# A change to a kernel

A Trainium2 kernel in raw Bass. Each change is traced through the code before it is run; then its result is given, and at the end why.

## The inputs

From the reference program:

~~~python
kernel_name = 'mk_adaln_ffn_d2_seqx_r8_7a10b1'
~~~

The reference program's inputs, by name, type and shape:

~~~text
x: float32 [128, 32, 128]
cond_8: float32 [128, 8]
L0_cond_W_base: float32 [128, 128]
L0_cond_b_base: float32 [128]
L0_cond_As: float32 [8, 16, 128]
L0_cond_Bs: float32 [8, 128, 16]
L0_ffn_weight: float32 [128, 128]
L0_ffn_gamma: float32 [128]
L0_ffn_beta: float32 [128]
L1_cond_skill_gate: float32 [8, 128, 512]
L1_cond_skill_up: float32 [8, 128, 512]
L1_cond_skill_down: float32 [8, 512, 128]
L1_cond_shared_gate: float32 [128, 512]
L1_cond_shared_up: float32 [128, 512]
L1_cond_shared_down: float32 [512, 128]
L1_ffn_w_gate: float32 [384, 128]
L1_ffn_w_up: float32 [384, 128]
L1_ffn_w_down: float32 [128, 384]
~~~

## The kernel

This version passes the check below. Parts that the changes do not touch are left out, as marked.

~~~python
from contextlib import ExitStack
import concourse.bass as bass
from concourse import mybir
F32 = mybir.dt.float32
F32R = mybir.dt.float32r
BF16 = mybir.dt.bfloat16
I32 = mybir.dt.int32
I16 = mybir.dt.int16
U16 = mybir.dt.uint16
U32 = mybir.dt.uint32
ALU = mybir.AluOpType
ACT = mybir.ActivationFunctionType
X = mybir.AxisListType.X
ADD, SUB, MUL = ALU.add, ALU.subtract, ALU.mult
RMAX = bass.bass_isa.ReduceOp.max
T = 32
E = 8
NT = 70
NSLOT = 288
CH = 18
RM = 12582912.0
EARLY = 3
class Queue:
    def __init__(self, sem):
        self.sem, self.n, self.items = sem, 0, []
    def do(self, fn, *waits, sig=True):
        self.n += bool(sig)
        self.items.append((waits, fn, self.sem if sig else None, 1))
        return (self.sem, self.n)
    def dma(self, fn, sem, count, *waits):
        self.items.append((waits, fn, sem, 16))
        return (sem, 16 * count)
    def wait(self, *waits):
        self.items.append((waits, None, None, 0))
    def emit(self, eng):
        seen = {}
        for waits, fn, sem, by in self.items:
            for s, v in waits:
                if v > seen.get(s.name, 0):
                    eng.wait_ge(s, v)
                    seen[s.name] = v
            if fn is not None:
                ins = fn(eng)
                if sem is not None:
                    ins.then_inc(sem, by)
def program(nc, x, cond, Wb, bb, As, Bs, fw, gamma, beta, sg, su, sd, hg, hu, hd, wg, wu, wd, out):
    ctx = ExitStack()
    with ctx:
        base = 16512
        off = [base]
        def at(name, shape, dt, o=None):
            n = 2 if dt in (BF16, I16, U16) else 4
            for d in shape[1:]:
                n *= d
            n = (n + 31) // 32 * 32
            if o is None:
                o = off[0]
                off[0] += n
            assert o + n <= 229344, (name, o + n)
            return nc.alloc_sbuf_tensor_at(name, shape, dt, offset=o)
        def sem(name):
            return ctx.enter_context(nc.semaphore(name))
        ps = ctx.enter_context(nc.psum_tensor("ps", [128, 4096], F32))
        bank = [ps[:, 512 * i:512 * i + 512] for i in range(8)]
        X1h = at("X1h", [128, T, 128], F32R)
        X1l = at("X1l", [128, T, 128], F32R)
        identF = at("identF", [128, 128], F32)
        identR = at("identR", [128, 128], F32R)
        WQ = at("WQ", [128, 9, 128], F32)
        Pm = at("Pm", [128, NSLOT], F32R)
        S = at("S", [128, 192], F32)
        S4 = at("S4", [128, 48], F32)
        etI = at("etI", [1, 72], I32)
        sidx = at("sidx", [128, 8], U32)
        R1 = off[0]
        WMh = [at(f"WMh{m}", [128, E * 512], F32R) for m in range(2)]
        WMl = [at(f"WMl{m}", [128, E * 512], F32R) for m in range(2)]
        WD = at("WD", [128, 2, E * 512], F32R)
        RB = off[0]
# ... lines 80 to 96 left out
        tern = at("tern", [128, 128], BF16)
        qT = at("qT", [128, T * 128], BF16, RB + 32768)
        o = RB + 16384
        wbr = at("wbr", [128, 128], F32, o)
        asr = at("asr", [128, 128], F32, o + 512)
# ... lines 102 to 111 left out
        tmpP = at("tmpP", [128, NSLOT], F32, o + 4224)
        ioi = at("ioi", [128, NSLOT], I32, o + 5376)
        etF = at("etF", [1, 72], F32, o + 6528)
        ST = at("ST", [128, 2, 52], F32, o + 7168)
        o = RB
        XW = CH * 128
        xg = [[at("xgh0", [128, XW], F32R, o + 40960), at("xgh1", [128, XW], F32R, o)],
# ... lines 119 to 125 left out
        SHh = [at(f"SHh{m}", [128, 512], F32R, o + 59392 + 2048 * m) for m in range(2)]
        SHl = [at(f"SHl{m}", [128, 512], F32R, o + 63488 + 2048 * m) for m in range(2)]
        SD = at("SD", [128, 2, 512], F32R, o + 67584)
        C = at("C", [128, T, 128], F32, R1)
        G0 = at("G0", [128, T, 128], F32, R1 + 16384)
        G1 = at("G1", [128, T, 128], F32, R1 + 32768)
        HSh = at("HSh", [128, 2, 4, 512], F32R, R1 + 49152)
        HSl = at("HSl", [128, 2, 4, 512], F32R, R1 + 65536)
        HbS = at("HbS", [128, 4, 512], F32, R1 + 81920)
        XCh = at("XCh", [128, 4096], F32R, R1 + 16384)
        XCl = at("XCl", [128, 4096], F32R, R1 + 32768)
        U = at("U", [128, 3, 4096], F32, R1 + 49152)
        G = at("G", [128, 3, 4096], F32, RB)
        WFh = at("WFh", [128, 6, 128], F32R, RB + 49152)
        WFl = at("WFl", [128, 6, 128], F32R, RB + 52224)
        WFd = at("WFd", [128, 3, 2, 128], F32R, RB + 55296)
        ob = at("ob", [128, 4, 512], F32, RB + 58368)
        tS = at("tS", [128, 4, 1024], F32, R1)
        C_i = at("C_i", [128, 4096], I16, RB + 40960)
        U_i = at("U_i", [128, 3 * 4096], I16, R1 + 49152)
        G_i = at("G_i", [128, 3 * 4096], I16, R1 + 16384)
        t_i = at("t_i", [128, 4, 1024], U16, R1 + 40960)
        UF = at("UF", [128, 6, 1024], F32, R1 + 73728)
        O_i = at("O_i", [128, 3, 4096], I16, R1 + 49152)
        Oh = at("Oh", [128, 3, 4096], F32R, RB)
        Ol = at("Ol", [128, 3, 4096], F32R, R1)
        yscr = nc.dram_tensor("yscr", (4 * NT, 4096), F32, kind="Internal").ap()
        pe, act, dve, pool, sp = (Queue(sem(n)) for n in ("s_pe", "s_act", "s_dve", "s_pool", "s_sp"))
        def tr(o_, i_, id_):
            return lambda e: e.transpose(o_, i_, id_)
        def mm(o_, l, r, start, stop):
            return lambda e: e.matmul(o_, l, r, start=start, stop=stop, skip_group_check=True)
        def cp(o_, i_):
            return lambda e: e.tensor_copy(o_, i_)
        def acp(o_, i_, func=ACT.Copy, **kw):
            return lambda e: e.activation(o_, i_, func, **kw)
        def tt(o_, a, b, op):
            return lambda e: e.tensor_tensor(o_, a, b, op)
        def ts(o_, a, s1, s2, op0, op1=ALU.bypass):
            return lambda e: e.tensor_scalar(o_, a, s1, s2, op0, op1)
        def stt(o_, a, s, b, op0, op1):
            return lambda e: e.scalar_tensor_tensor(out=o_, in0=a, scalar=s, in1=b, op0=op0, op1=op1)
        def red(o_, i_, op, absv=False):
            return lambda e: e.tensor_reduce(o_, i_, X, op, apply_absolute_value=absv)
        def split(src, hi, lo, *waits, free=()):
            a = act.do(acp(hi, src), *waits, *free)
            return a, dve.do(tt(lo, src, hi.bitcast(F32), SUB), a, *waits, *free)
        s_in = [sem(f"s_in{i}") for i in range(8)]
        s_stg = [sem(f"s_stg{i}") for i in range(4)]
        l_x, l_stg, stg_free = [], {}, {}
        def load_w(n):
            e_, m, b = n // 3, n % 3, n % 4
            src = (sg, su, sd)[m][e_]
            dst = stg[:, b, :]
            if m == 2:
                src, dst = src.rearrange("(c p) h -> p c h", p=128), dst.rearrange("p (c h) -> p c h", c=4)
            l_stg[n] = sp.dma(lambda e: e.dma_start(dst, src), s_stg[b], n // 4 + 1, *opt(stg_free, n - 4))
        def opt(d, k):
            return (d[k],) if k in d else ()
        l_cond = act.dma(lambda e: e.dma_start(S[:, 0:8], cond), s_in[0], 1)
        act.dma(lambda e: e.dma_start(asr[:, :], As.rearrange("e r c -> (e r) c")), s_in[1], 1)
        act.dma(lambda e: e.dma_start(bsr[:, :].rearrange("o (e r) -> o e r", e=E), Bs.rearrange("e o r -> o e r")), s_in[1], 2)
        l_w0 = act.dma(lambda e: e.dma_start(wbr[:, :], Wb), s_in[1], 3)
        def load_x(j):
            k = sem(f"s_x{j}")
            l_x.append(sp.dma(lambda e, j=j: e.dma_start(xin[:, 8 * j:8 * j + 8, :], x[:, 8 * j:8 * j + 8, :]), k, 1))
        load_x(0)
        load_w(0)
        load_w(1)
        load_x(1)
        sp.dma(lambda e: e.dma_start(fwr[:, :], fw), s_in[2], 1)
        sp.dma(lambda e: e.dma_start(S[:, 143:144], bb.rearrange("(n a) -> n a", a=1)), s_in[2], 2)
        load_x(2)
        sp.dma(lambda e: e.dma_start(S[:, 8:9], gamma.rearrange("(n a) -> n a", a=1)), s_in[2], 3)
        l_fw = sp.dma(lambda e: e.dma_start(S[:, 9:10], beta.rearrange("(n a) -> n a", a=1)), s_in[2], 4)
        load_x(3)
        load_w(2)
        load_w(3)
        pool.do(lambda e: e.memset(identF[:, :], 0.0))
        pool.do(lambda e: e.memset(ones[:, :], 1.0))
        k_io8 = pool.do(lambda e: e.iota(ioi[:, :], pattern=[[1, NSLOT]], base=0, channel_multiplier=0))
        k0 = pool.do(lambda e: e.memset(tri[:, :], 1.0))
        k_id = pool.do(lambda e: e.affine_select(out=identF[:, :], in_=identF[:, :], compare_op=ALU.not_equal, fill=1.0,
                                                 base=0, pattern=[[-1, 128]], channel_multiplier=1), k0)
        k_tri = pool.do(lambda e: e.affine_select(out=tri[:, :], in_=tri[:, :], compare_op=ALU.is_gt, fill=0.0,
                                                  base=0, pattern=[[1, 128]], channel_multiplier=-1), k0)
        nw = 0
        def split_w(count):
            nonlocal nw
            for n in range(nw, min(nw + count, 3 * E)):
                e_, m, b = n // 3, n % 3, n % 4
                ws = slice(512 * e_, 512 * e_ + 512)
                hi, lo = ((WMh[m][:, ws], WMl[m][:, ws]) if m < 2 else (WD[:, 0, ws], WD[:, 1, ws]))
                if n % 3 == 2 and n > 4:
                    a = pool.do(ts(hi, stg[:, b, :], 1.0, 0.0, MUL, ADD), l_stg[n])
                else:
                    a = act.do(acp(hi, stg[:, b, :]), l_stg[n])
                stg_free[n] = pool.do(tt(lo, stg[:, b, :], hi.bitcast(F32), SUB), a)
                if n + 4 < 3 * E:
                    load_w(n + 4)
# ... lines 226 to 314 left out
        def fill(k=1):
            for _ in range(k):
                next(routing, None)
        d_rm = dve.do(lambda e: e.memset(S4[:, 36:37], RM))
        RMC = S4[:, 36:37]
# ... lines 320 to 323 left out
        p_ = pe.do(tr(bank[7][:, 256:384], bsr[:, :], identF[:, :]))
        d_ws, a_ws = None, {}
        small = ((WbTh, WbTl), (AsTh, AsTl), (BTh, BTl))
        for i, (h_, l_) in enumerate(small):
            a_ws[i] = act.do(acp(h_[:, :], bank[7][:, 128 * i:128 * i + 128]), p_)
        fill(1)
        for i, (h_, l_) in enumerate(small):
# ... lines 331 to 334 left out
        def root(v, a):
            d_ = dve.do(lambda e: e.reciprocal(v[:, 36:40], v[:, 44:48]), a)
            yield
            d_ = dve.do(tt(v[:, 28:32], v[:, 36:40], v[:, 36:40], MUL), d_)
            yield
            d_ = dve.do(tt(v[:, 28:32], v[:, 28:32], v[:, 40:44], MUL), d_)
            yield
            d_ = dve.do(ts(v[:, 28:32], v[:, 28:32], -0.5, 1.5, MUL, ADD), d_)
            yield
            d_ = dve.do(tt(v[:, 44:48], v[:, 28:32], v[:, 36:40], MUL), d_)
            yield
            tok["st"] = dve.do(stt(v[:, 48:52], v[:, 24:28], -0.5, v[:, 44:48], MUL, MUL), d_)
        none = iter(())
        for n in range(13):
# ... lines 349 to 364 left out
            if 0 <= j < 8:
                a_zs[j] = act.do(acp(zs[:, :], AZ, ACT.Identity, bias=S[:, 143:144]), p_z[j], l_fw, *opt(p_n, j - 1))
                Z = A2[j % 2]
# ... lines 368 to 443 left out
        d_ = dve.do(red(S[:, 180:181], S[:, 184:192], ALU.max), d_red[7])
        def allmax(src, dst, d_):
            return pool.do(lambda e: e.partition_all_reduce(dst, src, 128, RMAX), d_)
        k_ = allmax(S[:, 180:181], S[:, 181:182], d_)
        d_ = dve.do(ts(S[:, 182:183], S[:, 181:182], 1e-8, 1.0 / 127, ALU.max, MUL), k_)
# ... lines 449 to 455 left out
        def quant(j):
            c = slice(512 * j, 512 * j + 512)
            a_q[j] = act.do(acp(xnT[:, c], xnT[:, c], ACT.Identity, scale=S[:, 183:184], bias=RMC), d_sa, d_rm)
            d_qt[j] = dve.do(ts(qT[:, c], xnT[:, c], RM, None, SUB), a_q[j], *lastA)
        def product(j):
            c = slice(512 * j, 512 * j + 512)
            for t in range(4):
                p_ = pe.do(mm(bank[j % 4][:, 128 * t:128 * t + 128], qT[:, c][:, 128 * t:128 * t + 128], tern[:, :],
                              True, True), d_qt[j], *opt(d_q, j - 4), sig=(t == 3))
            p_q[j] = p_
        def add_x(j):
            xj = xin[:, 4 * j:4 * j + 4, :].rearrange("p t c -> p (t c)")
            xh = X1h[:, 4 * j:4 * j + 4, :].rearrange("p t c -> p (t c)")
            xl = X1l[:, 4 * j:4 * j + 4, :].rearrange("p t c -> p (t c)")
            d_q[j] = dve.do(stt(xj, bank[j % 4], S[:, 180:181], xj, MUL, ADD), p_q[j])
            x_h[j] = act.do(acp(xh, xj), d_q[j])
            x_l[j] = pool.do(tt(xl, xj, xh.bitcast(F32), SUB), x_h[j])
        def early(j, part):
            nonlocal bx
            k = 4 + bx % 4
# ... lines 476 to 486 left out
        def expert_of(i):
            def ld(e):
                reg[i] = e.value_load(etI[0:1, i:i + 1], min_val=0, max_val=7 * 512)
            pe.items.append(((d_et,), ld, None, 0))
# ... lines 491 to 517 left out
            def wide(c):
                return c.rearrange("p (q a) -> p q a", a=1).broadcast_to([128, 36, 32])
# ... lines 520 to 530 left out
        BG, BU, BT, BY, BX = (bank[0], bank[1]), (bank[2], bank[3]), (bank[4], bank[5]), bank[6], bank[7]
# ... lines 532 to 576 left out
        def turn(i):
            b = i % 2
            for q in range(4):
                p_ = pe.do(tr(BT[b][:, 128 * q:128 * q + 128], Hb[:, b, 128 * q:128 * q + 128], identF[:, :]),
                           d_h[i], *fT[b], sig=(q == 3))
            fH[b] = (p_,)
            a = act.do(acp(HTh[:, b, :], BT[b]), p_, *fHT[b])
            s_ht[i] = dve.do(tt(HTl[:, b, :], BT[b], HTh[:, b, :].bitcast(F32), SUB), a)
            fT[b] = (s_ht[i],)
# ... lines 586 to 620 left out
        for i in range(NT + 2):
# ... lines 622 to 632 left out
            if nxt[1] < 4:
                if units[nxt]:
                    gather(nxt)
            elif i < NT:
                for j in range(4):
                    if units[("s", j)]:
# ... lines 639 to 643 left out
        l_g = None
        for k, D in enumerate((G0, G1)):
            l_g = pool.dma(lambda e, k=k, D=D: e.indirect_dma_start(
                out=D[:, :, :].rearrange("p t c -> p (t c)"), out_offset=None, in_=yscr[:, :],
                in_offset=bass.IndirectOffsetOnAxis(ap=sidx[:, k:k + 1], axis=0)), s_g, k + 1)
        fHS = [(), ()]
        h_lo, d_y, k_g, d_k = {}, {}, {}, {}
        d_c = []
        def shared_hidden(n):
            d_hb[n] = dve.do(tt(HbS[:, n % 4, :], Gb[:, n % 2, :], BU[n % 2], MUL), p_up[n], a_up[n], *opt(h_lo, n - 4), *moe_done)
            fU[n % 2] = (d_hb[n],)
        def shared_split(n):
            j, q = n // 4, n % 4
            a = act.do(acp(HSh[:, j % 2, q, :], HbS[:, n % 4, :]), d_hb[n], *fHS[j % 2], *moe_done)
            h_lo[n] = (dve if n < 5 or n > 29 else pool).do(tt(HSl[:, j % 2, q, :], HbS[:, n % 4, :], HSh[:, j % 2, q, :].bitcast(F32), SUB), a)
        def flat(A, j, a=0, b=4):
            return A[:, 4 * j + a:4 * j + b, :].rearrange("p t c -> p (t c)")
        def weigh(j):
            k_g[j] = pool.do(ts(flat(G0, j), flat(G0, j), S[:, 38:39], 0.0, MUL, ADD), l_g, d_w01)
            d_k[j] = dve.do(stt(flat(G0, j), flat(G1, j), S[:, 39:40], flat(G0, j), MUL, ADD), k_g[j])
        def shared_down(m):
            j, q = m // 4, m % 4
            B, ws = (BY, BT[0])[j % 2], slice(128 * (m % 4), 128 * (m % 4) + 128)
            hi, lo = HSh[:, j % 2, q, :], HSl[:, j % 2, q, :]
            pe.do(mm(B, SD[:, 0, ws], hi, q == 0, False), h_lo[m], *fYS[j % 2], sig=False)
            pe.do(mm(B, SD[:, 1, ws], hi, False, False), sig=False)
            p_ = pe.do(mm(B, SD[:, 0, ws], lo, False, q == 3), sig=(q == 3))
            if q == 3:
                fHS[j % 2] = (p_,)
                if j < EARLY:
                    d_y[j] = act.do(acp(flat(C, j), B), p_)
                else:
                    d_y[j] = dve.do(tt(flat(C, j), B, flat(C, j), ADD), p_, a_k[j])
                fYS[j % 2] = (d_y[j],)
        def turn_k(j):
            nonlocal fK
            for t in range(4):
                p_ = pe.do(tr(BT[1][:, 128 * t:128 * t + 128], G0[:, 4 * j + t, :], identF[:, :]), d_k[j], *fK, sig=(t == 3))
            if j < EARLY:
                d_y[j] = dve.do(tt(flat(C, j), BT[1], flat(C, j), ADD), p_, d_y[j])
                fK = (d_y[j],)
            else:
                a_k[j] = act.do(acp(flat(C, j), BT[1]), p_)
                fK = (a_k[j],)
        def largest_c(j):
            d_c.append(dve.do(red(S[:, 184 + j:185 + j], flat(C, j), ALU.max, True), d_y[j]))
        fK, a_k = moe_done, {}
        fYS = [(*fY, moe_done[1]), (*fY, moe_done[1])]
        def turn_wf(g_):
            nonlocal d_wf
            for q in range(3):
                p_ = pe.do(tr(BX[:, 128 * q:128 * q + 128], WQ[:, 3 * g_ + q, :], identF[:, :]), *fX, *opt(a_wf, g_ - 1),
                           *((d_wf,) if d_wf else ()), tok["wq"], *opt(d_hb, 15), sig=(q == 2))
            if g_ < 2:
                h_ = WFh[:, 3 * g_:3 * g_ + 3, :].rearrange("p k c -> p (k c)")
                l_ = WFl[:, 3 * g_:3 * g_ + 3, :].rearrange("p k c -> p (k c)")
            else:
                h_, l_ = WFd[:, :, 0, :], WFd[:, :, 1, :]
            src = BX[:, 0:384] if g_ < 2 else BX[:, 0:384].rearrange("p (k c) -> p k c", k=3)
            a_wf[g_], d_wf = split(src, h_, l_, p_)
        a_wf, d_wf = {}, None
        turns = {11: 0, 13: 1, 15: 2, 16: 3, 20: 4, 24: 5, 28: 6, 30: 7}
        largest = {13: 0, 15: 1, 16: 2, 18: 3, 22: 4, 26: 5, 30: 6}
        for n in range(34):
# ... lines 708 to 715 left out
            if n in turns:
                turn_k(turns[n])
            if n < 16 and units[("s", 4 + n // 4)]:
                gather(("s", 4 + n // 4))
            if n in (18, 20, 22):
                turn_wf((n - 18) // 2)
            if n % 2 and 9 <= n < 25:
                weigh((n - 9) // 2)
            if n in largest:
                largest_c(largest[n])
        largest_c(7)
        end2 = [(pe.sem, pe.n), (act.sem, act.n), (dve.sem, dve.n), (pool.sem, pool.n)]
        act.do(acp(S[:, 11:12], S[:, 13:14], ACT.Sigmoid))
        MX, SX, IX, SU, IU, SG_, IG, SGQ, S2, I2, S3, I3, _, _, _, SXQ, SGR = range(48, 65)
        def col(k):
            return S[:, k:k + 1]
        d_ = dve.do(red(S[:, 60:61], S[:, 184:192], ALU.max), *d_c)
        k_ = allmax(S[:, 60:61], col(MX), d_)
        d_ = dve.do(ts(col(SX), col(MX), 1.0 / 32767, 1e-12, MUL, ALU.max), k_)
        d_ix = dve.do(lambda e: e.reciprocal(col(IX), col(SX)), d_)
        d_sxq = dve.do(ts(col(SXQ), col(SX), 1.0 / 32767, None, MUL), d_)
        d_xc = {}
        def quant_c(j):
            cs = slice(512 * j, 512 * j + 512)
            a = act.do(acp(C_i[:, cs], flat(C, j), ACT.Identity, scale=col(IX)), d_ix, *end2)
            if j % 2:
                k_ = pool.do(ts(flat(C, j), C_i[:, cs], 1.0, 0.0, MUL, ADD), a)
                a = act.do(acp(XCh[:, cs], C_i[:, cs]), a)
                d_xc[j] = pool.do(tt(XCl[:, cs], flat(C, j), XCh[:, cs].bitcast(F32), SUB), a, k_, *end2)
            else:
                a = pool.do(ts(XCh[:, cs], C_i[:, cs], 1.0, 0.0, MUL, ADD), a, *end2) if j else act.do(acp(XCh[:, cs], C_i[:, cs]), a)
                d_xc[j] = dve.do(tt(XCl[:, cs], C_i[:, cs], XCh[:, cs].bitcast(F32), SUB), a, *end2)
        bi = 0
        fb = {k: tuple(end2) for k in range(8)}
        dred = []
        def up_gate(w_, j):
            nonlocal bi
            D, m = (U, G)[w_], 64 + 24 * w_ + 3 * j
            cs = slice(512 * j, 512 * j + 512)
            for q in range(3):
                k = bi % 8
                B = bank[k]
                wh, wl = WFh[:, 3 * w_ + q, :], WFl[:, 3 * w_ + q, :]
                pe.do(mm(B, wh, XCh[:, cs], True, False), d_xc[j], d_wf, *fb[k], sig=False)
                pe.do(mm(B, wl, XCh[:, cs], False, False), sig=False)
                p_ = pe.do(mm(B, wh, XCl[:, cs], False, True))
                a = act.do(acp(D[:, q, cs], B), p_, *end2)
                fb[k] = (a,)
                dred.append(dve.do(red(S[:, m + q:m + q + 1], D[:, q, cs], ALU.max, True), a))
                bi += 1
        def scale_of(w_):
            k1 = 61 + w_
            d_ = dve.do(red(col(k1), S[:, 64 + 24 * w_:88 + 24 * w_], ALU.max), dred[-1])
            k_ = allmax(col(k1), col(MX), d_)
            sc, iv = (SU, IU) if w_ == 0 else (SG_, IG)
            d_ = dve.do(ts(col(sc), col(MX), col(SXQ), 1e-12, MUL, ALU.max), k_, d_sxq)
            d_ = dve.do(lambda e, iv=iv, sc=sc: e.reciprocal(col(iv), col(sc)), d_)
            return dve.do(tt(col(iv), col(iv), col(SX), MUL), d_)
        order = ((0, 0), (0, 1), (0, 2), (1, 0), (0, 3), (0, 4), (1, 1), (0, 5), (1, 2), (0, 6), (1, 3), (0, 7),
                 (1, 4), (1, 5), (1, 6), (1, 7))
        quant_c(0)
        quant_c(1)
        for w_, j in order:
            if w_ == 0 and j + 2 < 8:
                quant_c(j + 2)
            up_gate(w_, j)
            if (w_, j) == (0, 7):
                d_su = scale_of(0)
        endu = (pe.sem, pe.n)
        Uf = U[:, :, :].rearrange("p k n -> p (k n)")
        Gf = G[:, :, :].rearrange("p k n -> p (k n)")
        edge = (0, 256, 768, *range(1536, 11777, 1024), 12288)
        NP = len(edge) - 1
        def pc(p):
            return slice(edge[p], edge[p + 1])
        def part(A, k, p):
            return A[:, k, 0:edge[p + 1] - edge[p]]
        ON_POOL = (2, 4, 6, 8, 10)
        PIECES = (0, 1, 3, 2, 5, 4, 7, 6, 9, 8, 11, 10, 12, 13)
        THEN = {0: (0,), 1: (1,), 3: (3,), 5: (5, 2), 7: (7, 4), 9: (9, 6), 11: (11, 8), 12: (12,), 13: (10, 13)}
        k_f = {}
        k_u = {}
        def whole_u(p):
            k_u[p] = pool.do(ts(U_i[:, pc(p)], Uf[:, pc(p)], col(IU), 0.0, MUL, ADD), d_su, *opt(k_u, p - 1))
        for p in range(7):
            whole_u(p)
        d_s = scale_of(1)
        a_g, a_s, k_t, d_y2, g3 = {}, {}, {}, {}, {}
        d_sgq = dve.do(ts(col(SGQ), col(SG_), 1.0 / 65536, None, MUL), d_s)
        d_sgq = dve.do(ts(col(SGR), col(SGQ), 1.0 / 32767, None, MUL), d_sgq)
        for n in range(NP + 1):
            if n < NP:
                a_g[n] = act.do(acp(G_i[:, pc(n)], Gf[:, pc(n)], ACT.Identity, scale=col(IG)), d_s, endu)
            p = n - 1
            if 0 <= p < NP:
                a_s[p] = act.do(acp(part(tS, p % 4, p), G_i[:, pc(p)], ACT.Sigmoid, scale=col(SG_)), a_g[p], endu, *opt(k_t, p - 4))
                k_t[p] = pool.do(ts(part(t_i, p % 4, p), part(tS, p % 4, p), 65536.0, 0.0, MUL, ADD), a_s[p], *opt(d_y2, p - 4))
                d_y2[p] = dve.do(tt(Gf[:, pc(p)], G_i[:, pc(p)], part(t_i, p % 4, p), MUL), k_t[p], a_g[p])
                k = p + 5
                if 7 <= k < NP:
                    whole_u(k)
                elif NP <= k < NP + len(ON_POOL):
                    r_ = ON_POOL[k - NP]
                    k_f[r_] = pool.do(ts(part(UF, k - NP, r_), U_i[:, pc(r_)], 1.0, 0.0, MUL, ADD), k_u[NP - 1])
                if p:
                    g3[p - 1] = dve.do(red(S[:, 65 + p:66 + p], Gf[:, pc(p - 1)], ALU.max, True), d_y2[p - 1])
        g3[NP - 1] = dve.do(red(S[:, 65 + NP:66 + NP], Gf[:, pc(NP - 1)], ALU.max, True), d_y2[NP - 1])
        d_ = dve.do(red(col(61), S[:, 66:66 + NP], ALU.max), g3[NP - 1])
        k_ = allmax(col(61), col(MX), d_)
        d_s2 = dve.do(ts(col(S2), col(MX), col(SGR), 1e-12, MUL, ALU.max), k_, d_sgq)
        d_ = dve.do(lambda e: e.reciprocal(col(I2), col(S2)), d_s2)
        d_s = dve.do(tt(col(I2), col(I2), col(SGQ), MUL), d_)
        d_i3 = dve.do(tt(col(I3), col(S2), col(SU), MUL), d_s2)
        d_i3 = dve.do(ts(col(SGR), col(I3), 1.0 / 32767, None, MUL), d_i3)
        o = {}
        for p in PIECES:
            a = act.do(acp(G_i[:, pc(p)], Gf[:, pc(p)], ACT.Identity, scale=col(I2)), d_s)
            if p in ON_POOL:
                a = act.do(acp(Gf[:, pc(p)], G_i[:, pc(p)]), a)
                o[p] = pool.do(tt(Gf[:, pc(p)], Gf[:, pc(p)], part(UF, ON_POOL.index(p), p), MUL), a, k_f[p])
            else:
                o[p] = dve.do(tt(Gf[:, pc(p)], G_i[:, pc(p)], U_i[:, pc(p)], MUL), a, k_u[NP - 1])
            for r_ in THEN.get(p, ()):
                d_ = dve.do(red(S[:, 66 + r_:67 + r_], Gf[:, pc(r_)], ALU.max, True), d_, o[r_])
        d_ = dve.do(red(col(61), S[:, 66:66 + NP], ALU.max), d_)
        k_x, l_o = {}, {}
        def whole(j):
            xh = X1h[:, 4 * j:4 * j + 4, :].rearrange("p t c -> p (t c)").bitcast(F32)
            xl = X1l[:, 4 * j:4 * j + 4, :].rearrange("p t c -> p (t c)").bitcast(F32)
            k_x[j] = pool.do(tt(ob[:, j % 4, :], xh, xl, ADD), *opt(l_o, j - 4), endu)
        whole(0)
        whole(1)
        k_ = allmax(col(61), col(MX), d_)
        d_ = dve.do(ts(col(S3), col(MX), col(SGR), 1e-12, MUL, ALU.max), k_, d_i3)
        d_ = dve.do(lambda e: e.reciprocal(col(62), col(S3)), d_)
        d_s = dve.do(tt(col(I3), col(I3), col(62), MUL), d_)
        s_ob = [sem(f"s_ob{k}") for k in range(4)]
        o_, d_o = {}, {}
        def quant_o(j):
            cs = slice(512 * j, 512 * j + 512)
            for q in (slice(0, 1), slice(1, 2), slice(2, 3)) if j < 1 else (slice(0, 3),):
                a = act.do(acp(O_i[:, q, cs], G[:, q, cs], ACT.Identity, scale=col(I3)), d_s)
                if j % 2:
                    a = pool.do(ts(Oh[:, q, cs], O_i[:, q, cs], 1.0, 0.0, MUL, ADD), a)
                else:
                    a = act.do(acp(Oh[:, q, cs], O_i[:, q, cs]), a)
                o_[j] = dve.do(tt(Ol[:, q, cs], O_i[:, q, cs], Oh[:, q, cs].bitcast(F32), SUB), a)
        p_o = {}
        def down_o(j):
            for t in range(4):
                c1 = slice(512 * j + 128 * t, 512 * j + 128 * t + 128)
                z = ps[:, 1024 * (j % 4) + 256 * t:1024 * (j % 4) + 256 * t + 256]
                for q in range(3):
                    pe.do(mm(z.rearrange("p (a n) -> p a n", a=2), Oh[:, q, c1], WFd[:, q, :, :], q == 0, False),
                          o_[j], *opt(d_o, j - 4), sig=False)
                    p_o[j, t] = pe.do(mm(z[:, 0:128], Ol[:, q, c1], WFd[:, q, 0, :], False, q == 2), sig=(q == 2 and t % 2))
        def add_o(j):
            r = j % 4
            if j >= 2:
                whole(j)
            for t in (0, 2) if j == 7 else (0,):
                w = 2 if j == 7 else 4
                zz = ps[:, 1024 * r + 256 * t:1024 * r + 256 * (t + w)].rearrange("p (t a n) -> p a t n", a=2, n=128)
                o3 = ob[:, r, 128 * t:128 * (t + w)].rearrange("p (t n) -> p t n", n=128)
                d_ = dve.do(stt(o3, zz[:, 0], col(S3), o3, MUL, ADD), p_o[j, t + w - 1], k_x[j])
                d_o[j] = dve.do(stt(o3, zz[:, 1], col(S3), o3, MUL, ADD), d_)
                l_o[j] = sp.dma(lambda e, t=t, w=w, o3=o3: e.dma_start(out[:, 4 * j + t:4 * j + t + w, :], o3),
                                s_ob[r], j // 4 + 1 + (t > 0), d_o[j])
        for n in range(10):
            if n < 8:
                quant_o(n)
            if 1 <= n < 9:
                down_o(n - 1)
            if n >= 2:
                add_o(n - 2)
        sp.wait(*(l_o[j] for j in range(4, 8)))
        block = ctx.enter_context(nc.Block())
        @block.sync
        def _(e):
            sp.emit(e)
        @block.gpsimd
        def _(e):
            pool.emit(e)
        @block.scalar
        def _(e):
            act.emit(e)
        @block.vector
        def _(e):
            dve.emit(e)
        @block.tensor
        def _(e):
            pe.emit(e)
_INS = ['x', 'cond_8', 'L0_cond_W_base', 'L0_cond_b_base', 'L0_cond_As', 'L0_cond_Bs', 'L0_ffn_weight', 'L0_ffn_gamma',
        'L0_ffn_beta', 'L1_cond_skill_gate', 'L1_cond_skill_up', 'L1_cond_skill_down', 'L1_cond_shared_gate',
        'L1_cond_shared_up', 'L1_cond_shared_down', 'L1_ffn_w_gate', 'L1_ffn_w_up', 'L1_ffn_w_down']
def kernel(**inputs):
# ... lines 912 to 917 left out
    for name in _INS:
        a = _np.ascontiguousarray(inputs[name])
        arrays[f"in_{name}_dram"] = a
        args.append(nc.dram_tensor(f"in_{name}_dram", a.shape, _mybir.dt.from_np(a.dtype), kind="ExternalInput").ap())
    args.append(nc.dram_tensor("out_0_dram", (128, 32, 128), _mybir.dt.float32, kind="ExternalOutput").ap())
    program(nc, *args)
    r = _run(nc, [arrays], core_ids=[0])
    return r.results[0]["out_0_dram"]
~~~

## The check

Each version is built for the chip and then run in the instruction-level simulator with its race detector on. The run must end, and the outputs must be finite and agree with the reference within bounds. A version can fail by a data race, a semaphore race, a deadlock, NaN or inf, wrong values, a read of memory that it has not written, or a refusal by the build. The simulator fills memory that was never written with NaN and refuses most reads of bytes that still belong to an earlier tile.

## Change 1, to the kernel above

~~~diff
--- before.py
+++ after.py
@@ -126,6 +126,7 @@
         SHh = [at(f"SHh{m}", [128, 512], F32R, o + 59392 + 2048 * m) for m in range(2)]
         SHl = [at(f"SHl{m}", [128, 512], F32R, o + 63488 + 2048 * m) for m in range(2)]
         SD = at("SD", [128, 2, 512], F32R, o + 67584)
+        X1w = at("X1w", [128, 4096], F32, base)
         C = at("C", [128, T, 128], F32, R1)
         G0 = at("G0", [128, T, 128], F32, R1 + 16384)
         G1 = at("G1", [128, T, 128], F32, R1 + 32768)
@@ -138,17 +139,12 @@
         G = at("G", [128, 3, 4096], F32, RB)
         WFh = at("WFh", [128, 6, 128], F32R, RB + 49152)
         WFl = at("WFl", [128, 6, 128], F32R, RB + 52224)
-        WFd = at("WFd", [128, 3, 2, 128], F32R, RB + 55296)
-        ob = at("ob", [128, 4, 512], F32, RB + 58368)
+        WFd = at("WFd", [128, 3, 128], F32, RB + 55296)
         tS = at("tS", [128, 4, 1024], F32, R1)
-        C_i = at("C_i", [128, 4096], I16, RB + 40960)
-        U_i = at("U_i", [128, 3 * 4096], I16, R1 + 49152)
-        G_i = at("G_i", [128, 3 * 4096], I16, R1 + 16384)
+        C_i = at("C_i", [128, 4096], I16, RB + 58368)
+        U_i = at("U_i", [128, 3 * 4096], I16, R1 + 16384)
         t_i = at("t_i", [128, 4, 1024], U16, R1 + 40960)
-        UF = at("UF", [128, 6, 1024], F32, R1 + 73728)
         O_i = at("O_i", [128, 3, 4096], I16, R1 + 49152)
-        Oh = at("Oh", [128, 3, 4096], F32R, RB)
-        Ol = at("Ol", [128, 3, 4096], F32R, R1)
         yscr = nc.dram_tensor("yscr", (4 * NT, 4096), F32, kind="Internal").ap()
         pe, act, dve, pool, sp = (Queue(sem(n)) for n in ("s_pe", "s_act", "s_dve", "s_pool", "s_sp"))
         def tr(o_, i_, id_):
@@ -694,12 +690,12 @@
             for q in range(3):
                 p_ = pe.do(tr(BX[:, 128 * q:128 * q + 128], WQ[:, 3 * g_ + q, :], identF[:, :]), *fX, *opt(a_wf, g_ - 1),
                            *((d_wf,) if d_wf else ()), tok["wq"], *opt(d_hb, 15), sig=(q == 2))
-            if g_ < 2:
-                h_ = WFh[:, 3 * g_:3 * g_ + 3, :].rearrange("p k c -> p (k c)")
-                l_ = WFl[:, 3 * g_:3 * g_ + 3, :].rearrange("p k c -> p (k c)")
-            else:
-                h_, l_ = WFd[:, :, 0, :], WFd[:, :, 1, :]
-            src = BX[:, 0:384] if g_ < 2 else BX[:, 0:384].rearrange("p (k c) -> p k c", k=3)
+            src = BX[:, 0:384]
+            if g_ == 2:
+                a_wf[g_] = act.do(acp(WFd[:, :, :].rearrange("p k c -> p (k c)"), src), p_)
+                return
+            h_ = WFh[:, 3 * g_:3 * g_ + 3, :].rearrange("p k c -> p (k c)")
+            l_ = WFl[:, 3 * g_:3 * g_ + 3, :].rearrange("p k c -> p (k c)")
             a_wf[g_], d_wf = split(src, h_, l_, p_)
         a_wf, d_wf = {}, None
         turns = {11: 0, 13: 1, 15: 2, 16: 3, 20: 4, 24: 5, 28: 6, 30: 7}
@@ -726,161 +722,185 @@
         largest_c(7)
         end2 = [(pe.sem, pe.n), (act.sem, act.n), (dve.sem, dve.n), (pool.sem, pool.n)]
         act.do(acp(S[:, 11:12], S[:, 13:14], ACT.Sigmoid))
-        MX, SX, IX, SU, IU, SG_, IG, SGQ, S2, I2, S3, I3, _, _, _, SXQ, SGR = range(48, 65)
+        SX, IX, SU, IU, SG_, IG, SGQ, S2, I2, S3, I3, SXQ, SGR, TMP, MXC, MXG, MXU, MX2, MX3, RC = range(44, 64)
+        GM, UM, G2M, OM = 66, 78, 90, 104
         def col(k):
             return S[:, k:k + 1]
-        d_ = dve.do(red(S[:, 60:61], S[:, 184:192], ALU.max), *d_c)
-        k_ = allmax(S[:, 60:61], col(MX), d_)
-        d_ = dve.do(ts(col(SX), col(MX), 1.0 / 32767, 1e-12, MUL, ALU.max), k_)
+        x1h = X1h[:, :, :].rearrange("p t c -> p (t c)").bitcast(F32)
+        x1l = X1l[:, :, :].rearrange("p t c -> p (t c)").bitcast(F32)
+        def slot(s):
+            return ps[:, 1024 * s:1024 * s + 1024]
+        def sloti(s):
+            return slot(s).bitcast(I32)
+        Uf = U[:, :, :].rearrange("p k n -> p (k n)")
+        Gf = G[:, :, :].rearrange("p k n -> p (k n)")
+        def pc(p):
+            return slice(1024 * p, 1024 * p + 1024)
+        d_ = dve.do(red(col(TMP), S[:, 184:192], ALU.max), *d_c)
+        k_ = allmax(col(TMP), col(MXC), d_)
+        d_ = dve.do(ts(col(SX), col(MXC), 1.0 / 32767, 1e-12, MUL, ALU.max), k_)
         d_ix = dve.do(lambda e: e.reciprocal(col(IX), col(SX)), d_)
         d_sxq = dve.do(ts(col(SXQ), col(SX), 1.0 / 32767, None, MUL), d_)
-        d_xc = {}
+        xch, xcl = {}, {}
         def quant_c(j):
             cs = slice(512 * j, 512 * j + 512)
             a = act.do(acp(C_i[:, cs], flat(C, j), ACT.Identity, scale=col(IX)), d_ix, *end2)
+            hi = XCh[:, cs].bitcast(F32)
+            if j == 0:
+                xch[j] = act.do(acp(XCh[:, cs], C_i[:, cs]), a)
+            else:
+                xch[j] = pool.do(ts(XCh[:, cs], C_i[:, cs], 1.0, 0.0, MUL, ADD), a, *end2)
             if j % 2:
                 k_ = pool.do(ts(flat(C, j), C_i[:, cs], 1.0, 0.0, MUL, ADD), a)
-                a = act.do(acp(XCh[:, cs], C_i[:, cs]), a)
-                d_xc[j] = pool.do(tt(XCl[:, cs], flat(C, j), XCh[:, cs].bitcast(F32), SUB), a, k_, *end2)
+                xcl[j] = pool.do(tt(XCl[:, cs], flat(C, j), hi, SUB), xch[j], k_)
             else:
-                a = pool.do(ts(XCh[:, cs], C_i[:, cs], 1.0, 0.0, MUL, ADD), a, *end2) if j else act.do(acp(XCh[:, cs], C_i[:, cs]), a)
-                d_xc[j] = dve.do(tt(XCl[:, cs], C_i[:, cs], XCh[:, cs].bitcast(F32), SUB), a, *end2)
-        bi = 0
-        fb = {k: tuple(end2) for k in range(8)}
-        dred = []
-        def up_gate(w_, j):
-            nonlocal bi
-            D, m = (U, G)[w_], 64 + 24 * w_ + 3 * j
-            cs = slice(512 * j, 512 * j + 512)
-            for q in range(3):
-                k = bi % 8
-                B = bank[k]
-                wh, wl = WFh[:, 3 * w_ + q, :], WFl[:, 3 * w_ + q, :]
-                pe.do(mm(B, wh, XCh[:, cs], True, False), d_xc[j], d_wf, *fb[k], sig=False)
+                xcl[j] = dve.do(tt(XCl[:, cs], C_i[:, cs], hi, SUB), xch[j], *end2)
+        fs = {s: tuple(end2) for s in range(4)}
+        g_red, u_red = {}, {}
+        def unit(w_, q, jp, s):
+            wh, wl = WFh[:, 3 * w_ + q, :], WFl[:, 3 * w_ + q, :]
+            for h in range(2):
+                j, B = 2 * jp + h, bank[2 * s + h]
+                cs = slice(512 * j, 512 * j + 512)
+                pe.do(mm(B, wh, XCh[:, cs], True, False), xch[j], d_wf, *fs[s], sig=False)
                 pe.do(mm(B, wl, XCh[:, cs], False, False), sig=False)
-                p_ = pe.do(mm(B, wh, XCl[:, cs], False, True))
-                a = act.do(acp(D[:, q, cs], B), p_, *end2)
-                fb[k] = (a,)
-                dred.append(dve.do(red(S[:, m + q:m + q + 1], D[:, q, cs], ALU.max, True), a))
-                bi += 1
-        def scale_of(w_):
-            k1 = 61 + w_
-            d_ = dve.do(red(col(k1), S[:, 64 + 24 * w_:88 + 24 * w_], ALU.max), dred[-1])
-            k_ = allmax(col(k1), col(MX), d_)
-            sc, iv = (SU, IU) if w_ == 0 else (SG_, IG)
-            d_ = dve.do(ts(col(sc), col(MX), col(SXQ), 1e-12, MUL, ALU.max), k_, d_sxq)
-            d_ = dve.do(lambda e, iv=iv, sc=sc: e.reciprocal(col(iv), col(sc)), d_)
+                p_ = pe.do(mm(B, wh, XCl[:, cs], False, True), xcl[j])
+            p = 4 * q + jp
+            a = act.do(acp((Uf, Gf)[w_][:, pc(p)], slot(s)), p_, *end2)
+            fs[s] = (a,)
+            return p, a
+        def largest_of(D, p, m, tok_):
+            return dve.do(red(S[:, m + p:m + p + 1], D[:, pc(p)], ALU.max, True), tok_)
+        def scale_of(sc, iv, mx):
+            d_ = dve.do(ts(col(sc), col(mx), col(SXQ), 1e-12, MUL, ALU.max), k_mx[mx], d_sxq)
+            d_ = dve.do(lambda e: e.reciprocal(col(iv), col(sc)), d_)
             return dve.do(tt(col(iv), col(iv), col(SX), MUL), d_)
-        order = ((0, 0), (0, 1), (0, 2), (1, 0), (0, 3), (0, 4), (1, 1), (0, 5), (1, 2), (0, 6), (1, 3), (0, 7),
-                 (1, 4), (1, 5), (1, 6), (1, 7))
+        k_mx = {}
+        def whole_max(m, n, mx, d_):
+            d_ = dve.do(red(col(mx), S[:, m:m + n], ALU.max), d_)
+            k_mx[mx] = allmax(col(mx), col(mx), d_)
         quant_c(0)
         quant_c(1)
-        for w_, j in order:
-            if w_ == 0 and j + 2 < 8:
-                quant_c(j + 2)
-            up_gate(w_, j)
-            if (w_, j) == (0, 7):
-                d_su = scale_of(0)
+        s = 0
+        for jp in range(4):
+            for q in range(3):
+                if jp < 3 and q:
+                    quant_c(2 * jp + 1 + q)
+                p, a = unit(1, q, jp, s % 4)
+                s += 1
+                g_red[p] = largest_of(Gf, p, GM, a)
+        whole_max(GM, 12, MXG, g_red[p])
+        a_g, a_s, k_t, d_y2, g2_red = {}, {}, {}, {}, {}
+        k_x = {}
+        def gate_q(p):
+            s_ = (2, 3, 0, 1)[p % 4]
+            a_g[p] = act.do(acp(sloti(s_), Gf[:, pc(p)], ACT.Identity, scale=col(IG)), d_ig, *fs[s_])
+        def gate_s(p):
+            s_ = (2, 3, 0, 1)[p % 4]
+            a_s[p] = act.do(acp(tS[:, p % 4, :], sloti(s_), ACT.Sigmoid, scale=col(SG_)), a_g[p], *xcl.values(),
+                            *opt(k_t, p - 4))
+        def gate_t(p):
+            k_t[p] = pool.do(ts(t_i[:, p % 4, :], tS[:, p % 4, :], 65536.0, 0.0, MUL, ADD), a_s[p], endu, *opt(d_y2, p - 4))
+        def gate_y(p):
+            s_ = (2, 3, 0, 1)[p % 4]
+            d_y2[p] = dve.do(tt(Gf[:, pc(p)], sloti(s_), t_i[:, p % 4, :], MUL), k_t[p])
+            fs[s_] = (d_y2[p],)
+        order = [(q, jp) for jp in range(4) for q in range(3)]
+        for n, (q, jp) in enumerate(order):
+            p, a = unit(0, q, jp, n % 2)
+            u_red[p] = largest_of(Uf, p, UM, a)
+            if n == 0:
+                d_ig = scale_of(SG_, IG, MXG)
+                d_ = dve.do(ts(col(SGQ), col(SG_), 1.0 / 65536, None, MUL), d_ig)
+                d_sgr = dve.do(ts(col(SGR), col(SGQ), 1.0 / 32767, None, MUL), d_)
+                for j in range(8):
+                    cs = slice(512 * j, 512 * j + 512)
+                    k_x[j] = pool.do(tt(X1w[:, cs], x1h[:, cs], x1l[:, cs], ADD), *end2)
+            if n == 3:
+                gate_q(0)
+            if n == 6:
+                gate_s(0)
+            if n == 9:
+                gate_q(1)
         endu = (pe.sem, pe.n)
-        Uf = U[:, :, :].rearrange("p k n -> p (k n)")
-        Gf = G[:, :, :].rearrange("p k n -> p (k n)")
-        edge = (0, 256, 768, *range(1536, 11777, 1024), 12288)
-        NP = len(edge) - 1
-        def pc(p):
-            return slice(edge[p], edge[p + 1])
-        def part(A, k, p):
-            return A[:, k, 0:edge[p + 1] - edge[p]]
-        ON_POOL = (2, 4, 6, 8, 10)
-        PIECES = (0, 1, 3, 2, 5, 4, 7, 6, 9, 8, 11, 10, 12, 13)
-        THEN = {0: (0,), 1: (1,), 3: (3,), 5: (5, 2), 7: (7, 4), 9: (9, 6), 11: (11, 8), 12: (12,), 13: (10, 13)}
-        k_f = {}
-        k_u = {}
-        def whole_u(p):
-            k_u[p] = pool.do(ts(U_i[:, pc(p)], Uf[:, pc(p)], col(IU), 0.0, MUL, ADD), d_su, *opt(k_u, p - 1))
-        for p in range(7):
-            whole_u(p)
-        d_s = scale_of(1)
-        a_g, a_s, k_t, d_y2, g3 = {}, {}, {}, {}, {}
-        d_sgq = dve.do(ts(col(SGQ), col(SG_), 1.0 / 65536, None, MUL), d_s)
-        d_sgq = dve.do(ts(col(SGR), col(SGQ), 1.0 / 32767, None, MUL), d_sgq)
-        for n in range(NP + 1):
-            if n < NP:
-                a_g[n] = act.do(acp(G_i[:, pc(n)], Gf[:, pc(n)], ACT.Identity, scale=col(IG)), d_s, endu)
-            p = n - 1
-            if 0 <= p < NP:
-                a_s[p] = act.do(acp(part(tS, p % 4, p), G_i[:, pc(p)], ACT.Sigmoid, scale=col(SG_)), a_g[p], endu, *opt(k_t, p - 4))
-                k_t[p] = pool.do(ts(part(t_i, p % 4, p), part(tS, p % 4, p), 65536.0, 0.0, MUL, ADD), a_s[p], *opt(d_y2, p - 4))
-                d_y2[p] = dve.do(tt(Gf[:, pc(p)], G_i[:, pc(p)], part(t_i, p % 4, p), MUL), k_t[p], a_g[p])
-                k = p + 5
-                if 7 <= k < NP:
-                    whole_u(k)
-                elif NP <= k < NP + len(ON_POOL):
-                    r_ = ON_POOL[k - NP]
-                    k_f[r_] = pool.do(ts(part(UF, k - NP, r_), U_i[:, pc(r_)], 1.0, 0.0, MUL, ADD), k_u[NP - 1])
-                if p:
-                    g3[p - 1] = dve.do(red(S[:, 65 + p:66 + p], Gf[:, pc(p - 1)], ALU.max, True), d_y2[p - 1])
-        g3[NP - 1] = dve.do(red(S[:, 65 + NP:66 + NP], Gf[:, pc(NP - 1)], ALU.max, True), d_y2[NP - 1])
-        d_ = dve.do(red(col(61), S[:, 66:66 + NP], ALU.max), g3[NP - 1])
-        k_ = allmax(col(61), col(MX), d_)
-        d_s2 = dve.do(ts(col(S2), col(MX), col(SGR), 1e-12, MUL, ALU.max), k_, d_sgq)
+        k_u, k_f = {}, {}
+        def u_q(p):
+            k_u[p] = pool.do(ts(U_i[:, pc(p)], Uf[:, pc(p)], col(IU), 0.0, MUL, ADD), d_iu, endu)
+        ON_POOL = (1, 4, 6, 8, 10)
+        d_ = dve.do(red(col(MXU), S[:, UM:UM + 12], ALU.max), u_red[p])
+        gate_t(0)
+        k_mx[MXU] = allmax(col(MXU), col(MXU), d_)
+        for n in range(12):
+            if n:
+                gate_s(n)
+                gate_t(n)
+            gate_y(n)
+            if n == 0:
+                d_iu = scale_of(SU, IU, MXU)
+            if n < 10:
+                gate_q(n + 2)
+            if n:
+                u_q(n - 1)
+                g2_red[n - 1] = largest_of(Gf, n - 1, G2M, d_y2[n - 1])
+        u_q(11)
+        whole = largest_of(Gf, 11, G2M, d_y2[11])
+        whole_max(G2M, 12, MX2, whole)
+        for p in ON_POOL:
+            k_f[p] = pool.do(ts(Uf[:, pc(p)], U_i[:, pc(p)], 1.0, 0.0, MUL, ADD), k_u[p])
+        d_s2 = dve.do(ts(col(S2), col(MX2), col(SGR), 1e-12, MUL, ALU.max), k_mx[MX2], d_sgr)
         d_ = dve.do(lambda e: e.reciprocal(col(I2), col(S2)), d_s2)
-        d_s = dve.do(tt(col(I2), col(I2), col(SGQ), MUL), d_)
-        d_i3 = dve.do(tt(col(I3), col(S2), col(SU), MUL), d_s2)
+        d_i2 = dve.do(tt(col(I2), col(I2), col(SGQ), MUL), d_)
+        d_i3 = dve.do(tt(col(I3), col(S2), col(SU), MUL), d_s2, d_iu)
         d_i3 = dve.do(ts(col(SGR), col(I3), 1.0 / 32767, None, MUL), d_i3)
-        o = {}
-        for p in PIECES:
-            a = act.do(acp(G_i[:, pc(p)], Gf[:, pc(p)], ACT.Identity, scale=col(I2)), d_s)
-            if p in ON_POOL:
-                a = act.do(acp(Gf[:, pc(p)], G_i[:, pc(p)]), a)
-                o[p] = pool.do(tt(Gf[:, pc(p)], Gf[:, pc(p)], part(UF, ON_POOL.index(p), p), MUL), a, k_f[p])
-            else:
-                o[p] = dve.do(tt(Gf[:, pc(p)], G_i[:, pc(p)], U_i[:, pc(p)], MUL), a, k_u[NP - 1])
-            for r_ in THEN.get(p, ()):
-                d_ = dve.do(red(S[:, 66 + r_:67 + r_], Gf[:, pc(r_)], ALU.max, True), d_, o[r_])
-        d_ = dve.do(red(col(61), S[:, 66:66 + NP], ALU.max), d_)
-        k_x, l_o = {}, {}
-        def whole(j):
-            xh = X1h[:, 4 * j:4 * j + 4, :].rearrange("p t c -> p (t c)").bitcast(F32)
-            xl = X1l[:, 4 * j:4 * j + 4, :].rearrange("p t c -> p (t c)").bitcast(F32)
-            k_x[j] = pool.do(tt(ob[:, j % 4, :], xh, xl, ADD), *opt(l_o, j - 4), endu)
-        whole(0)
-        whole(1)
-        k_ = allmax(col(61), col(MX), d_)
-        d_ = dve.do(ts(col(S3), col(MX), col(SGR), 1e-12, MUL, ALU.max), k_, d_i3)
-        d_ = dve.do(lambda e: e.reciprocal(col(62), col(S3)), d_)
-        d_s = dve.do(tt(col(I3), col(I3), col(62), MUL), d_)
+        pieces = (0, 1, 2, 3, 4, 5, 6, 7, 8, 9, 10, 11)
+        o_, late = {}, []
+        for n, p in enumerate(pieces):
+            s_ = n % 4
+            for h in (slice(0, 512), slice(512, 1024)) if n == 0 else (slice(0, 1024),):
+                cs = slice(1024 * p + h.start, 1024 * p + h.stop)
+                a = act.do(acp(sloti(s_)[:, h], Gf[:, cs], ACT.Identity, scale=col(I2)), d_i2, *fs[s_])
+                if p in ON_POOL:
+                    a = act.do(acp(Gf[:, cs], sloti(s_)[:, h]), a)
+                    o_[p] = pool.do(tt(Gf[:, cs], Gf[:, cs], Uf[:, cs], MUL), a, k_f[p])
+                    late.append(p)
+                else:
+                    a = o_[p] = dve.do(tt(Gf[:, cs], sloti(s_)[:, h], U_i[:, cs], MUL), a, k_u[p])
+            fs[s_] = (a,)
+            if p not in ON_POOL:
+                d_ = largest_of(Gf, p, OM, o_[p])
+                if len(late) > 1 or p == 11:
+                    d_ = largest_of(Gf, late[0], OM, o_[late.pop(0)])
+        for p in late:
+            d_ = largest_of(Gf, p, OM, o_[p])
+        whole_max(OM, 12, MX3, d_)
+        d_ = dve.do(ts(col(S3), col(MX3), col(SGR), 1e-12, MUL, ALU.max), k_mx[MX3], d_i3)
+        d_ = dve.do(lambda e: e.reciprocal(col(RC), col(S3)), d_)
+        d_s = dve.do(tt(col(I3), col(I3), col(RC), MUL), d_)
         s_ob = [sem(f"s_ob{k}") for k in range(4)]
-        o_, d_o = {}, {}
+        p_o, d_o, l_o = {}, {}, {}
+        def home(j, t):
+            return bank[0 if (j, t // 2) == (7, 1) else j]
         def quant_o(j):
             cs = slice(512 * j, 512 * j + 512)
             for q in (slice(0, 1), slice(1, 2), slice(2, 3)) if j < 1 else (slice(0, 3),):
                 a = act.do(acp(O_i[:, q, cs], G[:, q, cs], ACT.Identity, scale=col(I3)), d_s)
-                if j % 2:
-                    a = pool.do(ts(Oh[:, q, cs], O_i[:, q, cs], 1.0, 0.0, MUL, ADD), a)
-                else:
-                    a = act.do(acp(Oh[:, q, cs], O_i[:, q, cs]), a)
-                o_[j] = dve.do(tt(Ol[:, q, cs], O_i[:, q, cs], Oh[:, q, cs].bitcast(F32), SUB), a)
-        p_o = {}
+                eng = pool if j % 2 else dve
+                o_[j] = eng.do(ts(G[:, q, cs], O_i[:, q, cs], 1.0, 0.0, MUL, ADD), a)
         def down_o(j):
             for t in range(4):
                 c1 = slice(512 * j + 128 * t, 512 * j + 128 * t + 128)
-                z = ps[:, 1024 * (j % 4) + 256 * t:1024 * (j % 4) + 256 * t + 256]
                 for q in range(3):
-                    pe.do(mm(z.rearrange("p (a n) -> p a n", a=2), Oh[:, q, c1], WFd[:, q, :, :], q == 0, False),
-                          o_[j], *opt(d_o, j - 4), sig=False)
-                    p_o[j, t] = pe.do(mm(z[:, 0:128], Ol[:, q, c1], WFd[:, q, 0, :], False, q == 2), sig=(q == 2 and t % 2))
+                    p_o[j, t] = pe.do(mm(home(j, t)[:, 128 * t:128 * t + 128], G[:, q, c1], WFd[:, q, :], q == 0, q == 2),
+                                      o_[j], a_wf[2], *((d_o[0],) if j == 7 else ()), sig=(q == 2 and t % 2))
         def add_o(j):
-            r = j % 4
-            if j >= 2:
-                whole(j)
-            for t in (0, 2) if j == 7 else (0,):
-                w = 2 if j == 7 else 4
-                zz = ps[:, 1024 * r + 256 * t:1024 * r + 256 * (t + w)].rearrange("p (t a n) -> p a t n", a=2, n=128)
-                o3 = ob[:, r, 128 * t:128 * (t + w)].rearrange("p (t n) -> p t n", n=128)
-                d_ = dve.do(stt(o3, zz[:, 0], col(S3), o3, MUL, ADD), p_o[j, t + w - 1], k_x[j])
-                d_o[j] = dve.do(stt(o3, zz[:, 1], col(S3), o3, MUL, ADD), d_)
-                l_o[j] = sp.dma(lambda e, t=t, w=w, o3=o3: e.dma_start(out[:, 4 * j + t:4 * j + t + w, :], o3),
-                                s_ob[r], j // 4 + 1 + (t > 0), d_o[j])
+            w = 2 if j == 7 else 4
+            for t in range(0, 4, w):
+                cs = slice(512 * j + 128 * t, 512 * j + 128 * (t + w))
+                z = home(j, t)[:, 128 * t:128 * (t + w)]
+                d_o[j] = dve.do(stt(X1w[:, cs], z, col(S3), X1w[:, cs], MUL, ADD), p_o[j, t + w - 1], k_x[j])
+                l_o[j] = sp.dma(lambda e, cs=cs, t=t, w=w: e.dma_start(
+                    out[:, 4 * j + t:4 * j + t + w, :].rearrange("p t c -> p (t c)"), X1w[:, cs]),
+                    s_ob[j % 4], j // 4 + 1 + (t > 0), d_o[j])
         for n in range(10):
             if n < 8:
                 quant_o(n)
~~~

### Trace

1. Hunks in order.
 - Allocation: adds `X1w` (F32, at `base`); shrinks `WFd` to F32 [128,3,128]; moves `C_i` to RB+58368 and `U_i` to R1+16384; drops `ob`, `G_i`, `UF`, `Oh`, `Ol`.
 - `turn_wf`: group 2 becomes one ACT copy, no split.
 - Tail: new S columns 44..63, 66..101, 104..115; PSUM handled as four 1024-column slots (two banks each), also as int32; gate computed before up; sigmoid work starts under the up matmuls; final product in fp32; one bank per output chunk; residual summed in `X1w`.

2. Bytes. X1h starts at 16512 and R1 works out to 57344: 32768 for X1h and X1l, 1024 identities, 4608 WQ, 1152 Pm, 768 S, 192 S4, 288 etI, 32 sidx. RB = R1+98304 = 155648. `C_i` ends at RB+66560 = 222208, below 229344. G ends at RB+49152, WFh/WFl at RB+55296, WFd at RB+56832. None overlaps the new `C_i`. It does cover SHh and part of SHl, but its writer waits `*end2`, which holds the last PE count. Closed.

3. Is the in-place residual safe? `X1w` is exactly X1h's 16384 bytes. `k_x[j]` reads `x1h`, `x1l` and writes the same columns after `*end2`. All printed later matmuls read XCh/XCl, G or WF, not X1h. Each element is read and written at the same address by one Pool instruction. No later reader of X1h is printed.

4. `quant_c`. Calls: 0, 1, then for jp=0: 2, 3; jp=1: 4, 5; jp=2: 6, 7. Unit jp needs 2jp and 2jp+1, so the dictionaries are filled in time. Odd j: Pool rewrites C after `a`, the ACT read of C; then XCl waits `xch[j], k_`. Even j: DVE waits xch, which itself waited `a`. Matmuls wait `xch[j]` for the first and `xcl[j]` for the third.

5. `d_wf` now stops at group 1. DVE counts are in order, and group 1's DVE split follows group 0's, so WFh/WFl are covered. WFd has its own wait, `a_wf[2]`, in `down_o`. The group-2 transpose still waits `a_wf[1]` and `d_wf` before rewriting BX.

6. Gate units use s%4: slots 0..3 three times. Unit 4 waits `fs[0]`, the ACT read of unit 0. Banks 2s and 2s+1 are each opened with start=True by their own group, and ACT copies 1024 columns after the last matmul of both. Up units use n%2, slots 0 and 1; n=0 waits the ACT read of gate unit 8. Meanwhile `gate_q(0)` writes slot 2 and `gate_q(1)` slot 3, so no bank is shared with PE.

7. Could the early gate work clobber anything? tS covers C (R1..R1+16384). `gate_s` waits all of `xcl.values()`, which follow every ACT and Pool access to C. t_i covers XCl's tail: `gate_t` waits `endu`, after the last up matmul. U_i covers XCh and half of XCl: `u_q` waits `endu` too. Each bytes' last reader is behind one of those waits.

8. Gate loop. n=0: y(0) reads slot 2; q(2) writes slot 0 on `fs[0]` from up unit 10. n=1: s(1) reads slot 3, q(3) writes slot 1. n=2: q(4) writes slot 2, waiting d_y2[0], which transitively follows a_s[0]. n=9: q(11) writes slot 1 after d_y2[7]. DVE on slot n and ACT on slots n+1 and n+2 are always different banks. tS and t_i rings of four are held by `k_t[p-4]` and `d_y2[p-4]`.

9. Is there a cycle? ACT's `gate_q(0)` waits d_ig; DVE reaches it after u_red[0], which needs only up unit 0, ahead on ACT. Pool has MXG's allmax before the k_x block. After the loop Pool runs gate_t(0), then MXU's allmax; DVE runs the MXU reduction, gate_y(0), then `scale_of(SU...)`. gate_y(0) needs gate_t(0), and scale_of needs the allmax. No arrow turns back.

10. Operands. ACT writes int32 to PSUM: a 4-byte dtype, as the Trainium skill's "PSUM — Partial Sum Buffer" demands for engine writes. DVE products take one PSUM input, `sloti`, and one SBUF input, within that page's one-PSUM-input rule. Pool touches only SBUF in `ts`, `tt` and allmax. Writing two banks by one ACT instruction is not forbidden there; the skill states multi-bank reads.

11. Allmax in place, `allmax(col(mx), col(mx), ...)`: source and destination are the same column, fully overlapping. The earlier calls used separate columns. The skill does not say whether this library call tolerates it; with one value per partition, an ordinary implementation reads its input before writing the result. A small residual risk.

12. S columns. The twenty names match range(44, 64). Ranges 66..77, 78..89, 90..101, 104..115 are disjoint. SGR is read by d_s2 before d_i3 overwrites it, with an explicit token chain. Older contents of 44..47 have owners in omitted lines; nothing printed reads those columns of S later.

13. Final pieces. n=0 halves use bank 0 then bank 1, so DVE reading the first half meets no ACT write. n=4 rewrites slot 0 after the DVE product of n=0. For p=1 the ACT copy back releases slot 1. Late list: p=5 pops 1, p=7 pops 4, p=9 pops 6, p=11 pops 8, and the tail takes 10. All twelve OM columns are written, and d_ is the last DVE count. O_i covers U pieces 0..5; its ACT write waits d_s, after every product.

14. Scales. Int32 replaces int16 with identical factors: SGQ, SGR, I2 and I3 keep their formulas. G becomes integer fp32 values against unsplit fp32 WFd, both operands F32, so no high/low term is missing.

15. Output. Chunk j uses bank j, its four t groups finishing one after another, so a start clears only the bits of finished groups. For j=7, t=2 and 3 go to bank 0 columns 256..511 after d_o[0], while DVE reads bank 7 after p_o[7,1]. The tokens used are t=3, or t=1 and 3, all signalled. The j=7 stores reach 32 and 48 on s_ob[3], and only 48 is waited on.

16. Deferred lambdas: the output one binds cs, t and w; reciprocals use function arguments or constants. Nothing printed captures a rebound name.

17. Weighing: no fault found. The riskiest new access is U_i/t_i over XCh/XCl, closed by `endu`; tS over C is closed by `*xcl.values()`. What remains is the in-place allmax, the two-bank ACT write and omitted lines. The forecast is a pass.

Verdict before the run: it passes the check (chance of passing: 84 in 100).

### Result

The version passed the check. It also gave the right result on a Trainium2 chip.

## Why change 1 passed

A near version read memory that it had not written, or went out of bounds:

~~~text
RuntimeError: Attempt to read data for sbuf tensor X1w_113 (id: 70) accessed memory that's potentially conflicting with
  - X1h_49 (line 60, 
~~~

From that version to this one:

~~~diff
--- before.py
+++ after.py
@@ -128,5 +128,4 @@
         SD = at("SD", [128, 2, 512], F32R, o + 67584)
         X1w = at("X1w", [128, 4096], F32, base)
-        X1v = at("X1v", [128, 4096], F32, base + 16384)
         C = at("C", [128, T, 128], F32, R1)
         G0 = at("G0", [128, T, 128], F32, R1 + 16384)
@@ -728,4 +727,6 @@
         def col(k):
             return S[:, k:k + 1]
+        x1h = X1h[:, :, :].rearrange("p t c -> p (t c)").bitcast(F32)
+        x1l = X1l[:, :, :].rearrange("p t c -> p (t c)").bitcast(F32)
         def slot(s):
             return ps[:, 1024 * s:1024 * s + 1024]
@@ -815,5 +816,5 @@
                 for j in range(8):
                     cs = slice(512 * j, 512 * j + 512)
-                    k_x[j] = pool.do(tt(X1w[:, cs], X1w[:, cs], X1v[:, cs], ADD), *end2)
+                    k_x[j] = pool.do(tt(X1w[:, cs], x1h[:, cs], x1l[:, cs], ADD), *end2)
             if n == 3:
                 gate_q(0)
@@ -877,5 +878,7 @@
         d_s = dve.do(tt(col(I3), col(I3), col(RC), MUL), d_)
         s_ob = [sem(f"s_ob{k}") for k in range(4)]
-        p_o, l_o = {}, {}
+        p_o, d_o, l_o = {}, {}, {}
+        def home(j, t):
+            return bank[0 if (j, t // 2) == (7, 1) else j]
         def quant_o(j):
             cs = slice(512 * j, 512 * j + 512)
@@ -888,15 +891,15 @@
                 c1 = slice(512 * j + 128 * t, 512 * j + 128 * t + 128)
                 for q in range(3):
-                    p_o[j, t] = pe.do(mm(bank[j][:, 128 * t:128 * t + 128], G[:, q, c1], WFd[:, q, :], q == 0, q == 2),
-                                      o_[j], a_wf[2], sig=(q == 2 and t % 2))
+                    p_o[j, t] = pe.do(mm(home(j, t)[:, 128 * t:128 * t + 128], G[:, q, c1], WFd[:, q, :], q == 0, q == 2),
+                                      o_[j], a_wf[2], *((d_o[0],) if j == 7 else ()), sig=(q == 2 and t % 2))
         def add_o(j):
             w = 2 if j == 7 else 4
             for t in range(0, 4, w):
                 cs = slice(512 * j + 128 * t, 512 * j + 128 * (t + w))
-                z = bank[j][:, 128 * t:128 * (t + w)]
-                d_o = dve.do(stt(X1w[:, cs], z, col(S3), X1w[:, cs], MUL, ADD), p_o[j, t + w - 1], k_x[j])
+                z = home(j, t)[:, 128 * t:128 * (t + w)]
+                d_o[j] = dve.do(stt(X1w[:, cs], z, col(S3), X1w[:, cs], MUL, ADD), p_o[j, t + w - 1], k_x[j])
                 l_o[j] = sp.dma(lambda e, cs=cs, t=t, w=w: e.dma_start(
                     out[:, 4 * j + t:4 * j + t + w, :].rearrange("p t c -> p (t c)"), X1w[:, cs]),
-                    s_ob[j % 4], j // 4 + 1 + (t > 0), d_o)
+                    s_ob[j % 4], j // 4 + 1 + (t > 0), d_o[j])
         for n in range(10):
             if n < 8:
~~~

The easiest place to break is the in-place residual sum. `X1w` lies at `base`, on the bytes of `X1h`. This version reads the operands through `x1h` and `x1l`, views of the tensors that wrote them. It then writes `X1w` in `k_x[j] = pool.do(tt(X1w[:, cs], x1h[:, cs], x1l[:, cs], ADD), *end2)`. The later read of `X1w` in `add_o` waits for `k_x[j]`, so its bytes were written under that name.

The near version read `X1w[:, cs]` and `X1v[:, cs]` before anything wrote them under those names. Its message names a read of `X1w_113` conflicting with `X1h_49`, which fits exactly this line. The rule comes from the check and the message: most reads of bytes that still belong to an earlier tensor are refused, this one among them. The addresses and the F32 bits would have been the same.

The same pair of versions differs in `home`. Before, PE could write columns 256 to 511 of bank 7 while DVE read columns 0 to 255, after `p_o[7, 1]`. The skill page on PSUM calls two engines on one bank and quadrant at once a collision. Now that half goes to bank 0 and waits for `d_o[0]`. The near run stopped earlier, so this collision is not run.

The trace in hindsight. The forecast was right. Step 3 decided the residual: it named the reads through `x1h` and `x1l`, the write to the same columns and the `*end2` wait. It did not state the ownership rule that makes these names necessary. Step 15 closed the bank 7 risk with the move to bank 0 after `d_o[0]`. Step 1 is false in "one bank per output chunk": `home` sends the second half of chunk 7 to bank 0, as step 15 itself says. The other recounted addresses, slots, columns and semaphore values agree with the code. Step 12 leaned on omitted lines for older contents of columns 44 to 47. Step 11 guessed at the in-place `allmax`, and step 10 left the two-bank ACT write open. The simulator pass and the right chip result settle these for this kernel's shapes.

To carry over. When a change lays a new named SBUF tensor over live data, check that its first access is a write and that the old data is read through the old tensor's name. When an output bank is consumed in halves, check that PE is not still filling the other half of that bank.
